# A change to a kernel

A Trainium2 kernel in Tile. Each change is traced through the code before it is run; then its result is given, and at the end why.

## The inputs

From the reference program:

~~~python
kernel_name = 'mk_cond_resid_d2_seqx_r2_135c8f'
~~~

The reference program's inputs, by name, type and shape:

~~~text
x: float32 [64, 128, 2048]
itok_B_0_15: int32 [64]
itok_B_78_3631: int32 [64]
L0_cond_weights: float32 [16, 128, 128]
L1_cond_log_dt: float32 [128]
L1_cond_C: float32 [128, 64, 2]
L1_cond_log_A_real: float32 [128, 64]
L1_cond_A_imag: float32 [128, 64]
L1_cond_D: float32 [128]
~~~

## The kernel

This version passes the check below.

~~~python
import math
from contextlib import ExitStack
import numpy as np
import concourse.bass as bass
import concourse.tile as tile
from concourse import mybir
from concourse._compat import with_exitstack
from concourse.masks import make_identity
F32 = mybir.dt.float32
I32 = mybir.dt.int32
AF = mybir.ActivationFunctionType
ALU = mybir.AluOpType
PSUM = bass.MemoryType.PSUM
DRAM = bass.MemoryType.DRAM
P = 128
MAGIC = 12582912.0
MAGIC12 = 3072.0
TWO_PI = 6.283185
INV_2PI = 1.0 / (2.0 * math.pi)
INV_2PI_HI = round(INV_2PI * 2**14) / 2**14
INV_2PI_LO = INV_2PI - INV_2PI_HI
LN2_HI = round(math.log(2.0) * 2**14) / 2**14
LN2_LO = math.log(2.0) - LN2_HI
LOG2E = 1.0 / math.log(2.0)
DRE, FHI, FLO, PHI = range(4)
AMP, NAMPX, LR, LI = range(4)
NPAR = 4
Q = 128
SEGS = (1024, 1024)
TP = 4
ATAN = [
    c / (4 * math.pi)
    for c in (
        0.9999993329,
        -0.3332985605,
        0.1994653599,
        -0.1390853351,
        0.0964200441,
        -0.0559098861,
        0.0218612288,
        -0.0040540580,
    )
]
def _weave(*chains):
    chains = list(chains)
    while chains:
        for chain in list(chains):
            if chain in chains and next(chain, chain) is chain:
                chains = [c for c in chains if c is not chain]
            yield
def _exp(V, out, x, k, ki):
    V.tensor_scalar(x, x, -87.0, 88.0, ALU.max, ALU.min)
    yield
    V.tensor_scalar(k, x, LOG2E, MAGIC, ALU.mult, ALU.add)
    yield
    V.tensor_scalar(k, k, MAGIC, None, ALU.subtract)
    yield
    V.scalar_tensor_tensor(x, k, -LN2_HI, x, ALU.mult, ALU.add)
    yield
    V.scalar_tensor_tensor(x, k, -LN2_LO, x, ALU.mult, ALU.add)
    yield
    V.tensor_scalar(out, x, 1.0 / math.factorial(8), None, ALU.mult)
    yield
    V.tensor_scalar(ki, k, 127.0, float(2**23), ALU.add, ALU.mult)
    for d in range(7, 0, -1):
        V.scalar_tensor_tensor(out, out, 1.0 / math.factorial(d), x, ALU.add, ALU.mult)
        yield
    V.scalar_tensor_tensor(out, out, 1.0, ki.bitcast(F32), ALU.add, ALU.mult)
    yield
class _Parameters:
    def __init__(self, nc, pool, psp, wk, ident, log_dt, c_in, log_a_real, a_imag):
        self.nc, self.V, self.psp, self.wk, self.ident = nc, nc.vector, psp, wk, ident
        N = self.N = a_imag.shape[1]
        self.pool = pool
        self.logs = self.new("logs", N + 1)
        nc.scalar.dma_start(self.logs[:, 0:1], log_dt.rearrange("(h o) -> h o", o=1))
        nc.scalar.dma_start(self.logs[:, 1 : N + 1], log_a_real)
        self.aim = self.new("aim")
        nc.scalar.dma_start(self.aim, a_imag)
        self.cc = pool.tile([P, N, 2], F32, tag="cc", name="cc")
        nc.scalar.dma_start(self.cc, c_in)
        self.exps = self.new("exps", N + 1)
        self.dre, self.dim = self.new("dre"), self.new("dim")
        self.fhi, self.flo = self.new("fhi"), self.new("flo")
        self.turns = pool.tile([P, 2, 2, N], F32, tag="turns", name="turns")
        self.trig = pool.tile([P, 2, 2, N], F32, tag="trig", name="trig")
        self.half = self.new("half")
        self.em, self.mag, self.den = self.new("em"), self.new("mag"), self.new("den")
        self.ar, self.ai = self.new("ar"), self.new("ai")
        self.gr, self.gi = self.new("gr"), self.new("gi")
        self.phi = pool.tile([P, 2, N], F32, tag="phi", name="phi")
        self.turn1 = pool.tile([P, 2, N], F32, tag="turn1", name="turn1")
    def new(self, name, n=None, dtype=F32):
        return self.pool.tile([P, n or self.N], dtype, tag=name, name=name)
    def rates(self):
        N, V = self.N, self.V
        yield from _exp(V, self.exps, self.logs, self.new("xl_k", N + 1), self.new("xl_ki", N + 1, I32))
        dt = self.exps[:, 0:1]
        V.tensor_scalar(self.dim, self.aim, dt, None, ALU.mult)
        yield
        V.tensor_scalar(self.dre, self.exps[:, 1 : N + 1], dt, -1.0, ALU.mult, ALU.mult)
        yield
    def frequencies(self):
        V, dim, fhi, flo, turns = self.V, self.dim, self.fhi, self.flo, self.turns
        hi, lo = self.new("hi"), self.new("lo")
        tk = self.pool.tile([P, 2, self.N], F32, tag="tk", name="tk")
        V.tensor_scalar(lo, dim, 4097.0, None, ALU.mult)
        yield
        V.tensor_scalar(fhi, dim, INV_2PI, MAGIC12, ALU.mult, ALU.add)
        V.tensor_tensor(hi, lo, dim, ALU.subtract)
        yield
        V.tensor_scalar(fhi, fhi, MAGIC12, None, ALU.subtract)
        V.tensor_tensor(hi, lo, hi, ALU.subtract)
        yield
        V.tensor_scalar(turns[:, 0, 0, :], fhi, 1.0, None, ALU.mult)
        V.tensor_scalar(turns[:, 0, 1, :], fhi, float(Q), None, ALU.mult)
        V.tensor_tensor(lo, dim, hi, ALU.subtract)
        yield
        V.scalar_tensor_tensor(flo, hi, INV_2PI_HI, fhi, ALU.mult, ALU.subtract)
        V.tensor_scalar(tk, turns[:, 0], MAGIC, MAGIC, ALU.add, ALU.subtract)
        yield
        V.scalar_tensor_tensor(flo, lo, INV_2PI_HI, flo, ALU.mult, ALU.add)
        V.tensor_tensor(turns[:, 0], turns[:, 0], tk, ALU.subtract)
        yield
        V.scalar_tensor_tensor(flo, dim, INV_2PI_LO, flo, ALU.mult, ALU.add)
        yield
        for i, steps in enumerate((1.0, float(Q))):
            V.scalar_tensor_tensor(turns[:, 0, i, :], flo, steps, turns[:, 0, i, :], ALU.mult, ALU.add)
        yield
        V.tensor_scalar(tk, turns[:, 0], MAGIC, MAGIC, ALU.add, ALU.subtract)
        yield
        V.tensor_tensor(turns[:, 0], turns[:, 0], tk, ALU.subtract)
        yield
        V.tensor_scalar(turns[:, 1], turns[:, 0], 0.25, None, ALU.add)
        yield
        V.tensor_scalar(tk, turns[:, 1], MAGIC, MAGIC, ALU.add, ALU.subtract)
        yield
        V.tensor_tensor(turns[:, 1], turns[:, 1], tk, ALU.subtract)
        yield
    def sines(self):
        self.nc.scalar.activation(self.trig, self.turns, AF.Sin, scale=TWO_PI)
        self.nc.scalar.activation(self.half, self.turns[:, 0, 0, :], AF.Sin, scale=TWO_PI / 2)
    def decays(self):
        V, x, em = self.V, self.new("x"), self.em
        V.tensor_scalar(x, self.dre, -32.0, 1.0 / 64, ALU.max, ALU.mult)
        yield
        V.tensor_scalar(em, x, 1.0 / math.factorial(9), None, ALU.mult)
        yield
        for d in range(8, 0, -1):
            V.scalar_tensor_tensor(em, em, 1.0 / math.factorial(d), x, ALU.add, ALU.mult)
            yield
        for _ in range(6):
            V.scalar_tensor_tensor(em, em, 2.0, em, ALU.add, ALU.mult)
            yield
    def inverse(self):
        V, are, aim = self.V, self.exps[:, 1 : self.N + 1], self.aim
        big, tmp, ar, ai, den = self.new("big"), self.new("tmp0"), self.ar, self.ai, self.den
        V.scalar_tensor_tensor(big, aim, -1.0, aim, ALU.mult, ALU.max)
        yield
        V.tensor_tensor(big, big, are, ALU.max)
        yield
        V.reciprocal(big, big)
        yield
        V.scalar_tensor_tensor(ar, are, -1.0, big, ALU.mult, ALU.mult)
        V.tensor_tensor(ai, aim, big, ALU.mult)
        yield
        V.tensor_tensor(den, ar, ar, ALU.mult)
        V.tensor_tensor(tmp, ai, ai, ALU.mult)
        yield
        V.tensor_tensor(den, den, tmp, ALU.add)
        yield
        V.reciprocal(den, den)
        yield
        V.tensor_tensor(den, den, big, ALU.mult)
        yield
    def decay_of_chunk(self):
        arg = self.new("arg")
        self.V.tensor_scalar(arg, self.dre, float(Q), None, ALU.mult)
        yield
        yield from _exp(self.V, self.mag, arg, self.new("xm_k"), self.new("xm_ki", None, I32))
    def gains(self):
        V, trig, half, em = self.V, self.trig, self.half, self.em
        zr, zi, nr, ni = self.new("zr"), self.new("zi"), self.new("nr"), self.new("ni")
        t1, t2, gr, gi = self.new("t1"), self.new("t2"), self.gr, self.gi
        V.tensor_tensor(half, half, half, ALU.mult)
        V.tensor_tensor(zr, em, trig[:, 1, 0, :], ALU.mult)
        V.scalar_tensor_tensor(zi, em, 1.0, trig[:, 0, 0, :], ALU.add, ALU.mult)
        V.scalar_tensor_tensor(zr, half, -2.0, zr, ALU.mult, ALU.add)
        cr, ci = self.cc[:, :, 0], self.cc[:, :, 1]
        V.tensor_tensor(t1, ci, zi, ALU.mult)
        V.tensor_tensor(ni, cr, zi, ALU.mult)
        V.tensor_tensor(nr, cr, zr, ALU.mult)
        V.tensor_tensor(t2, ci, zr, ALU.mult)
        V.tensor_tensor(nr, nr, t1, ALU.subtract)
        V.tensor_tensor(ni, ni, t2, ALU.add)
        V.tensor_tensor(gr, nr, self.ar, ALU.mult)
        V.tensor_tensor(t2, nr, self.ai, ALU.mult)
        V.tensor_tensor(t1, ni, self.ai, ALU.mult)
        V.tensor_tensor(gi, ni, self.ar, ALU.mult)
        V.tensor_tensor(gr, gr, t1, ALU.add)
        V.tensor_tensor(gi, gi, t2, ALU.subtract)
        V.tensor_tensor(gr, gr, self.den, ALU.mult)
        V.tensor_tensor(gi, gi, self.den, ALU.mult)
        yield
    def phases(self):
        V, gr, gi, phi = self.V, self.gr, self.gi, self.phi[:, 0, :]
        a, b, z, zz = self.new("a"), self.new("b"), self.new("z"), self.new("zz")
        sw, neg = self.new("sw"), self.new("neg")
        V.scalar_tensor_tensor(a, gr, -1.0, gr, ALU.mult, ALU.max)
        V.scalar_tensor_tensor(b, gi, -1.0, gi, ALU.mult, ALU.max)
        yield
        V.tensor_tensor(z, a, b, ALU.max)
        V.tensor_tensor(sw, b, a, ALU.is_gt)
        yield
        V.tensor_scalar(z, z, 1e-30, None, ALU.max)
        V.tensor_tensor(a, a, b, ALU.min)
        yield
        V.reciprocal(z, z)
        yield
        V.tensor_tensor(z, z, a, ALU.mult)
        yield
        V.tensor_tensor(zz, z, z, ALU.mult)
        V.tensor_scalar(neg, gr, 0.0, None, ALU.is_lt)
        yield
        V.tensor_scalar(phi, zz, ATAN[7], None, ALU.mult)
        yield
        for d in range(6, 0, -1):
            V.scalar_tensor_tensor(phi, phi, ATAN[d], zz, ALU.add, ALU.mult)
            yield
        V.scalar_tensor_tensor(phi, phi, ATAN[0], z, ALU.add, ALU.mult)
        yield
        for mirror, at in ((sw, 0.125), (neg, 0.25)):
            V.tensor_scalar(a, phi, -2.0, at, ALU.mult, ALU.add)
            yield
            V.tensor_tensor(a, a, mirror, ALU.mult)
            yield
            V.tensor_tensor(phi, phi, a, ALU.add)
            yield
        V.tensor_scalar(a, gi, 0.0, -2.0, ALU.is_lt, ALU.mult)
        yield
        V.scalar_tensor_tensor(phi, a, 1.0, phi, ALU.add, ALU.mult)
        yield
        V.tensor_scalar(self.phi[:, 1, :], phi, 0.25, None, ALU.add)
        yield
    def phase_sines(self):
        self.nc.scalar.activation(self.turn1, self.phi, AF.Sin, scale=TWO_PI)
    def sizes(self):
        V, gr, gi = self.V, self.gr, self.gi
        sin, cos = self.turn1[:, 0, :], self.turn1[:, 1, :]
        self.wr, self.wi = self.new("wr"), self.new("wi")
        p, q, self.amp = self.new("p"), self.new("q"), self.new("amp")
        V.tensor_tensor(p, sin, sin, ALU.mult)
        V.tensor_tensor(q, sin, cos, ALU.mult)
        yield
        V.tensor_scalar(p, p, -4.0, 2.0, ALU.mult, ALU.add)
        V.scalar_tensor_tensor(q, q, 4.0, gi, ALU.mult, ALU.mult)
        yield
        V.tensor_tensor(p, p, gr, ALU.mult)
        yield
        V.tensor_tensor(self.amp, p, q, ALU.add)
        yield
        V.tensor_tensor(self.wr, self.amp, cos, ALU.mult)
        V.scalar_tensor_tensor(self.wi, self.amp, -1.0, sin, ALU.mult, ALU.mult)
        yield
    def steps_of_chunk(self):
        self.lr, self.li = self.new("lr"), self.new("li")
        self.V.tensor_tensor(self.lr, self.mag, self.trig[:, 1, 1, :], ALU.mult)
        self.V.tensor_tensor(self.li, self.mag, self.trig[:, 0, 1, :], ALU.mult)
        yield
    def spread(self, name, *rows):
        N, V = self.N, self.V
        out = self.pool.tile([P, 4, 2, N], F32, tag=name, name=name)
        for i, (src, scale) in enumerate(rows):
            V.tensor_scalar(out[:, i], src.unsqueeze(1).to_broadcast([P, 2, N]), scale, None, ALU.mult)
        return out
    def lay(self, name, rows, n, to, swapped=None):
        ps = self.psp.tile([P, 4, P], F32, tag="tr", name=name, bufs=2)
        for k in range(n):
            self.nc.tensor.transpose(ps[:, k, :], rows[:, k].rearrange("p a n -> p (a n)"), self.ident)
        for f in range(2):
            lanes = slice(f * self.N, (f + 1) * self.N)
            got = ps[lanes, 0:n, :].rearrange("p k (j f d) -> p f k j d", f=2, d=2)
            self.V.tensor_copy(to(lanes, f, n), got[:, f])
            if swapped is not None:
                self.V.tensor_copy(to(lanes, f, n)[:, swapped], got[:, 1 - f, swapped])
    def row(self, table, r0):
        return lambda lanes, f, n: table[lanes, r0 : r0 + n, :].rearrange("p k (j d) -> p k j d", d=2)
    def weight(self, lanes, f, n):
        return self.wk[lanes, 0:n, :, f].rearrange("p k (j d) -> p k j d", d=2)
@with_exitstack
def cond_resid_ssm_kernel(
    ctx: ExitStack,
    tc: tile.TileContext,
    x: bass.AP,
    cond: bass.AP,
    length: bass.AP,
    weights: bass.AP,
    log_dt: bass.AP,
    c_in: bass.AP,
    log_a_real: bass.AP,
    a_imag: bass.AP,
    d_in: bass.AP,
    out: bass.AP,
):
    nc = tc.nc
    ctx.enter_context(tc.manual_schedule())
    B, C, L = x.shape
    S = weights.shape[0]
    N = a_imag.shape[1]
    NS = len(SEGS)
    SL = SEGS[0]
    HL = SL // 2
    KK = HL // Q
    NQ = 2 * KK
    BK = 512
    NP = C // 2
    GP = 8 // KK
    NG = NP // GP
    CG = 2 * GP
    NT = NP // TP
    NE = Q + 1
    KP = 2 * Q
    assert sum(SEGS) == L and set(SEGS) == {SL} and KK == 4
    assert C == P == Q and B == P // 2 and N == P // 2 and TP * Q == BK
    I8 = mybir.dt.uint8
    const = ctx.enter_context(tc.tile_pool(name="const", bufs=1))
    tab = ctx.enter_context(tc.tile_pool(name="tab", bufs=1))
    big = ctx.enter_context(tc.tile_pool(name="big", bufs=10))
    s0 = ctx.enter_context(tc.tile_pool(name="s0", bufs=4))
    dram = ctx.enter_context(tc.tile_pool(name="dram", bufs=1, space=DRAM))
    psp = ctx.enter_context(tc.tile_pool(name="psp", bufs=1, space=PSUM))
    scr = [dram.tile([P, C, HL], F32, tag=f"scr{s}", name=f"scr{s}") for s in range(NS)]
    kpad = dram.tile([C, KP], F32, tag="kpad", name="kpad")
    btd = dram.tile([NG, P, GP * 4 * N], F32, tag="btd", name="btd")
    carry = dram.tile([NP, P, 2, B], F32, tag="carry", name="carry")
    ci = const.tile([1, B], I32, tag="ci", name="ci")
    wres = const.tile([P, S, C], F32, tag="wres", name="wres")
    ident = const.tile([P, P], F32, tag="ident", name="ident")
    ptab = const.tile([P, NPAR, NP], F32, tag="ptab", name="ptab")
    mask = const.tile([P, NS, HL], I8, tag="mask", name="mask")
    xbs, w1s = {}, {}
    BT = 2
    QB = SL // BK
    AHEAD = 9
    WAHEAD = 3
    def fetch(s, n):
        xbs[s, n] = big.tile([P, BT, SL], F32, tag="x", name=f"xb_{s}_{n}")
        src = x[n * BT : (n + 1) * BT, :, s * SL : (s + 1) * SL]
        nc.sync.dma_start(xbs[s, n], src.rearrange("b c t -> c b t"))
    def weigh(s, b):
        w1s[s, b] = s0.tile([P, C], F32, tag="w1", name=f"w1_{s}_{b}")
        at = nc.values_load(
            ci[:, b : b + 1],
            engines=(mybir.EngineType.Pool,),
            min_val=0,
            max_val=S - 1,
            skip_runtime_bounds_check_because="it is clamped above",
        )
        nc.gpsimd.tensor_copy(w1s[s, b], wres[:, bass.ds(at, 1), :].rearrange("p s d -> p (s d)"))
    def project(s, b, q, ps, n_banks=1):
        n, r = divmod(b, BT)
        own = xbs[s, n][:, r, :]
        for k in range(n_banks):
            cols = slice((q + k) * BK, (q + k + 1) * BK)
            nc.tensor.matmul(ps[:, k], w1s[s, b], own[:, cols], start=True, stop=True)
        cols = slice(q * BK, (q + n_banks) * BK)
        nc.scalar.copy(own[:, cols], ps.rearrange("p k t -> p (k t)"))
        if q + n_banks == QB:
            to = scr[s].rearrange("(f b) c t -> b c f t", f=2)[b]
            nc.scalar.dma_start(to, own.rearrange("c (f t) -> c f t", f=2))
            del w1s[s, b]
            if r == BT - 1:
                del xbs[s, n]
    def batch0(b):
        if b % BT == 0 and b // BT + AHEAD < B // BT:
            fetch(0, b // BT + AHEAD)
        if b + WAHEAD < B:
            weigh(0, b + WAHEAD)
        project(0, b, 0, psp.tile([P, QB, BK], F32, tag="y", name=f"p0_0_{b}", bufs=2), QB)
    V = nc.vector
    es = [tab.tile([P, TP, 2, NE], F32, tag=f"e{g}", name=f"e_{g}") for g in range(NT)]
    def par_of(row, g, i):
        return gtab[:, row, g * TP + i : g * TP + i + 1]
    def exps(g):
        for i in range(TP):
            nc.scalar.activation(es[g][:, i, 0, :], steps, AF.Exp, scale=par_of(DRE, g, i))
    early = tc.tile_pool(name="early", bufs=1)
    earlies = early.__enter__()
    gtab = earlies.tile([P, NPAR, NP], F32, tag="gtab", name="gtab")
    wk = earlies.tile([P, 2, NP, 2], F32, tag="wk", name="wk")
    drow = earlies.tile([2, NP], F32, tag="drow", name="drow")
    quarter = earlies.tile([P, 1], F32, tag="quarter", name="quarter")
    steps = earlies.tile([P, NE], F32, tag="steps", name="steps")
    with tc.tile_pool(name="setup", bufs=1) as setup:
        craw = setup.tile([1, B], I32, tag="craw", name="craw")
        nc.scalar.dma_start(craw, cond.rearrange("(o b) -> o b", o=1))
        nc.sync.dma_start(wres, weights.rearrange("s c d -> c s d"))
        par = _Parameters(nc, setup, psp, wk, ident, log_dt, c_in, log_a_real, a_imag)
        make_identity(nc, ident)
        for n in range(AHEAD):
            fetch(0, n)
        cf = setup.tile([1, B], F32, tag="cf", name="cf")
        ck = setup.tile([1, B], F32, tag="ck", name="ck")
        V.memset(quarter, math.pi / 2)
        V.memset(wk, 0.0)
        zero = setup.tile([P, Q], F32, tag="zero", name="zero")
        V.memset(zero, 0.0)
        V.tensor_copy(cf, craw)
        V.tensor_scalar(ck, cf, 0.0, float(S), ALU.is_lt, ALU.mult)
        V.tensor_tensor(cf, cf, ck, ALU.add)
        V.tensor_scalar(cf, cf, 0.0, float(S - 1), ALU.max, ALU.min)
        V.tensor_copy(ci, cf)
        V.tensor_tensor(wres, wres, ident.unsqueeze(1).to_broadcast([P, S, C]), ALU.add)
        for b in range(WAHEAD):
            weigh(0, b)
        li = setup.tile([P, 1], I32, tag="li", name="li")
        with nc.allow_non_contiguous_dma(reason="128 gains and 64 lengths"):
            nc.scalar.dma_start(
                drow.rearrange("c (j d) -> c j d", d=2), d_in.rearrange("(j c d) -> c j d", c=2, d=2)
            )
            for f in range(2):
                nc.scalar.dma_start(li[f * B : (f + 1) * B, :], length.rearrange("(b o) -> b o", o=1))
        nc.scalar.dma_start(kpad[:, Q:KP], zero)
        stepi = setup.tile([P, NE], I32, tag="stepi", name="stepi")
        ti = setup.tile([P, HL], I32, tag="ti", name="ti")
        nc.gpsimd.iota(stepi, [[-1, NE]], base=Q, channel_multiplier=0)
        nc.gpsimd.iota(ti, [[1, HL]], base=0, channel_multiplier=0)
        def run(chain, n=None):
            for _ in chain if n is None else zip(range(n), chain):
                pass
        lf = setup.tile([P, 1], F32, tag="lf", name="lf")
        tf = setup.tile([P, HL], F32, tag="tf", name="tf")
        def masks():
            V.tensor_scalar(drow, drow, 1.0, None, ALU.add)
            V.tensor_copy(lf, li)
            V.tensor_copy(steps, stepi)
            yield
            V.tensor_copy(tf, ti)
            yield
            V.tensor_scalar(tf[B:P], tf[B:P], float(HL), None, ALU.add)
            yield
            for s in range(NS):
                if s:
                    V.tensor_scalar(tf, tf, float(SL), None, ALU.add)
                    yield
                V.tensor_scalar(mask[:, s, :], tf, lf, None, ALU.is_lt)
                yield
        run(par.rates())
        freq = par.frequencies()
        others = _weave(par.decays(), par.decay_of_chunk(), par.inverse())
        run(_weave(freq, others), 32)
        run(freq)
        rows = par.spread("rows1", (par.dre, 1.0), (par.fhi, 1.0), (par.flo, 1.0))
        run(others, 12)
        for b in range(3):
            batch0(b)
        par.sines()
        run(others)
        batch0(3)
        par.lay("ppar_1", rows, 3, par.row(gtab, DRE))
        run(par.gains())
        phases = _weave(par.phases(), masks(), par.steps_of_chunk())
        for b in range(4, 10):
            batch0(b)
            run(phases, 12)
            if b >= 6:
                exps(b - 6)
        run(phases)
        rows = par.spread("rows2", (par.phi[:, 0, :], 1.0))
        par.phase_sines()
        par.lay("ppar_2", rows, 1, par.row(gtab, PHI))
        run(par.sizes())
        batch0(10)
        rows = par.spread("rows3", (par.amp, 1.0), (par.amp, -1.0), (par.lr, 1.0), (par.li, 1.0))
        batch0(11)
        par.lay("ppar_3", rows, 4, par.row(ptab, AMP), swapped=1)
        rows = par.spread("rows4", (par.wr, 1.0), (par.wi, 1.0))
        par.lay("ppar_4", rows, 2, par.weight)
    ts, ks = {}, {}
    tmp = tc.tile_pool(name="tmp", bufs=1)
    tmps = tmp.__enter__()
    def angles(g):
        t = ts[g] = tmps.tile([P, 2, TP, NE], F32, tag="t", name=f"t_{g}", bufs=4)
        a, r = t[:, 0], t[:, 1]
        for i in range(TP):
            V.tensor_scalar(a[:, i, :], steps, par_of(FHI, g, i), None, ALU.mult)
            yield
        V.tensor_scalar(r, a, MAGIC, MAGIC, ALU.add, ALU.subtract)
        yield
        V.tensor_tensor(a, a, r, ALU.subtract)
        yield
        for i in range(TP):
            V.tensor_scalar(r[:, i, :], steps, par_of(FLO, g, i), par_of(PHI, g, i), ALU.mult, ALU.add)
            yield
        V.tensor_tensor(a, a, r, ALU.add)
        yield
        V.tensor_scalar(r, a, MAGIC, MAGIC, ALU.add, ALU.subtract)
        yield
        V.tensor_tensor(a, a, r, ALU.subtract)
        yield
        V.scalar_tensor_tensor(r, a, -1.0, a, ALU.mult, ALU.max)
        later(2, sines, g)
        if g % 4 == 3 and g + 1 < NT:
            for k in range(4):
                later(2 + (k + 1) // 2, exps, g + 1 + k)
        yield
    def sines(g):
        nc.scalar.activation(ts[g][:, 0], ts[g][:, 0], AF.Sin, scale=TWO_PI)
        nc.scalar.activation(ts[g][:, 1], ts[g][:, 1], AF.Sin, bias=quarter, scale=-TWO_PI)
    def products(g):
        V.tensor_tensor(es[g][:, :, 1, :], ts[g][:, 0], es[g][:, :, 0, :], ALU.mult)
        yield
        V.tensor_tensor(es[g][:, :, 0, :], ts[g][:, 1], es[g][:, :, 0, :], ALU.mult)
        del ts[g]
        for lag, step in ((3, lags), (4, keep_lags), (6, gain_lags), (8, store_lags)):
            later(lag, step, g)
        yield
    def lags(g):
        pk = ks[g] = psp.tile([2, TP, Q], F32, tag="tr", name=f"pk_{g}", bufs=2)
        for i in range(TP):
            for part in range(2):
                w = wk[:, part, g * TP + i, :]
                nc.tensor.matmul(pk[:, i, :], w, es[g][:, i, part, 1:NE], start=(part == 0), stop=(part == 1))
    def keep_lags(g):
        krow = tmps.tile([2, TP, Q], F32, tag="krow", name=f"krow_{g}", bufs=3)
        nc.scalar.copy(krow, ks[g])
        ks[g] = krow
    def gain_lags(g):
        last = ks[g][:, :, Q - 1]
        V.tensor_tensor(last, last, drow[:, g * TP : (g + 1) * TP], ALU.add)
    def store_lags(g):
        h0 = 2 * g * TP
        nc.gpsimd.dma_start(kpad[h0 : h0 + 2 * TP, 0:Q].rearrange("(p c) q -> c p q", c=2), ks.pop(g))
    SPAN = 28
    pieces = [(s, b, q) for s in range(1, NS) for b in range(B) for q in range(QB)]
    FILL = 12
    begun = told = done = 0
    def due(i):
        return min(len(pieces), FILL + (len(pieces) - FILL) * (i + 1) // SPAN)
    def some(n):
        nonlocal done
        for s, b, q in pieces[done : done + n]:
            weights_for(done + WAHEAD * QB + 1)
            project(s, b, q, psp.tile([P, 1, BK], F32, tag="tr", name=f"p0_{s}_{b}_{q}", bufs=2))
            done += 1
    def fetches(n):
        nonlocal begun
        while begun < min(n + BT * QB, len(pieces)):
            fetch(pieces[begun][0], pieces[begun][1] // BT)
            begun += BT * QB
    def weights_for(n):
        nonlocal told
        while told < min(n, len(pieces)):
            weigh(*pieces[told][:2])
            told += QB
    plan = {}
    def later(lag, step, g):
        plan.setdefault(now + lag, []).append((step, g))
    def tables():
        for g in range(NT + 2):
            if g < NT:
                yield from angles(g)
            elif g > NT:
                yield from [None] * 12
            if g >= 2:
                yield from products(g - 2)
    making = tables()
    for now in range(12, B + 9):
        if now < B:
            batch0(now)
        for step, g in plan.pop(now, ()):
            step(g)
        for _ in range(6):
            next(making, None)
        if now == 60:
            fetches(FILL)
    assert not plan and next(making, None) is None
    tmp.__exit__(None, None, None)
    early.__exit__(None, None, None)
    s1 = ctx.enter_context(tc.tile_pool(name="s1", bufs=2))
    xs, us, ss, bts, tts, ys = {}, {}, {}, {}, {}, {}
    half = [slice(0, B), slice(B, P)]
    NI = NS * NG
    def seg(i):
        return divmod(i, NG)
    def load(i):
        s, g = seg(i)
        xs[i] = big.tile([P, CG, HL], F32, tag="x", name=f"x_{i}")
        nc.sync.dma_start(xs[i], scr[s][:, g * CG : (g + 1) * CG, :])
    def toeplitz(i):
        s, g = seg(i)
        tts[i] = s1.tile([P, CG, Q], F32, tag="tt", name=f"tt_{i}")
        row = kpad[g * CG : (g + 1) * CG, :]
        nc.gpsimd.dma_start(tts[i], bass.AP(row.tensor, row.offset, [[1, P], [KP, CG], [1, Q]]))
    def input_weights(i):
        s, g = seg(i)
        bts[i] = s1.tile([P, GP, 4, N], F32, tag="bt", name=f"bt_{i}")
        if s > 0:
            nc.sync.dma_start(bts[i].rearrange("p d k m -> p (d k m)"), btd[g])
            return
        pb = psp.tile([P, GP, 4, N], F32, tag="tr", name=f"pb_{i}", bufs=2)
        for d in range(GP):
            pair = g * GP + d
            for part in range(2):
                to = pb[:, d, part : 4 - part : 3 - 2 * part, :]
                nc.tensor.transpose(to, es[pair // TP][:, pair % TP, part, 1:NE], ident)
        nc.scalar.copy(bts[i], pb)
    def keep_weights(i):
        s, g = seg(i)
        if s == 0 and NS > 1:
            nc.sync.dma_start(btd[g], bts[i].rearrange("p d k m -> p (d k m)"))
    def channel(n):
        return n % 2 * 2 + n // 2
    def turn(i, n):
        c = channel(n)
        u = s1.tile([P, KK, P], F32, tag="u", name=f"u_{i}_{n}", bufs=CG + 2)
        tr = psp.tile([P, KK, P], F32, tag="tr", name=f"tr_{i}_{n}", bufs=2)
        for k in range(KK):
            nc.tensor.transpose(tr[:, k, :], xs[i][:, c, k * Q : (k + 1) * Q], ident)
        nc.scalar.copy(u, tr)
        us[i, n] = u
    def states(i):
        s, g = seg(i)
        ss[i] = s1.tile([P, GP, 3, KK + 1, 2, B], F32, tag="s", name=f"s_{i}", bufs=2)
        first = ss[i][:, :, :, 0, 0, :]
        if s == 0:
            nc.gpsimd.memset(first, 0.0)
        else:
            for d in range(GP):
                nc.gpsimd.dma_start(first[:, d, 0:2], carry[g * GP + d])
    def inputs(i, n):
        s, g = seg(i)
        d, c = divmod(n, 2)
        nv = BK - B if s == NS - 1 else BK
        v = psp.tile([P, BK], F32, tag="v", name=f"v_{i}_{n}", bufs=2)
        w = bts[i][:, d, 2 * c : 2 * c + 2, :].rearrange("p k m -> p (k m)")
        nc.tensor.matmul(v[:, 0:nv], w, us[i, n].rearrange("p k r -> p (k r)")[:, 0:nv], start=True, stop=True)
        for part, row in ((0, AMP), (1, NAMPX)):
            lanes = half[c ^ part]
            own = ss[i][half[c], d, part, 1:, :, :].rearrange("p k f b -> p (k f b)")
            amp = ptab[lanes, row, g * GP + d : g * GP + d + 1]
            nc.scalar.activation(own[:, 0:nv], v[lanes, 0:nv], AF.Copy, scale=amp)
    def scan(i, lo, hi):
        s, g = seg(i)
        st = ss[i]
        def times(row, new, src, own, d):
            pair = g * GP + d
            factor = ptab[:, row, pair : pair + 1]
            nc.vector.scalar_tensor_tensor(new[:, d, 0:2], src, factor, own[:, d, 0:2], ALU.mult, ALU.add)
        for m in range(max(lo, 1 if s == 0 else 0), min(hi, NQ if s < NS - 1 else NQ - 1)):
            f, k = divmod(m, KK)
            old, own = st[:, :, :, k, f, :], st[:, :, :, k + 1, f, :]
            new = st[:, :, :, 0, 1, :] if m == KK - 1 else own
            for d in range(GP):
                times(LR, new, old[:, d, 0:2], own, d)
                if d == 0:
                    nc.vector.tensor_scalar(old[:, :, 2], old[:, :, 0], -1.0, None, ALU.mult)
            for d in range(GP):
                times(LI, new, old[:, d, 1:3], new, d)
    def carry_on(i):
        s, g = seg(i)
        if s < NS - 1:
            for d in range(GP):
                nc.gpsimd.dma_start(carry[g * GP + d], ss[i][:, d, 0:2, KK, 1, :])
    def inside(i, n):
        if n % 2 == 0:
            ys[i, n // 2] = psp.tile([P, 2, KK, Q], F32, tag="y", name=f"y_{i}_{n}", bufs=2)
        y = ys[i, n // 2][:, n % 2]
        u = us.pop((i, n))
        for k in range(KK):
            nc.tensor.matmul(
                y[:, k, :], u[:, k, :], tts[i][:, n, :], start=(k == 0), stop=False, skip_group_check=True
            )
    def outputs(i, d):
        s, g = seg(i)
        pair = g * GP + d
        st = ss[i]
        e = es[pair // TP]
        for k in range(KK):
            for part in range(2):
                for c in range(2):
                    nc.tensor.matmul(
                        ys[i, d][:, c, k, :],
                        st[half[c], d, part, k, :, :].rearrange("p f b -> p (f b)"),
                        e[half[c], pair % TP, part, 0:Q],
                        start=False,
                        stop=(part == 1),
                        skip_group_check=True,
                    )
        keep_k = mask[:, s, :].rearrange("r (k t) -> r k t", k=KK)
        nc.vector.copy_predicated(
            xs[i][:, d::2, :].rearrange("r c (k t) -> r c k t", k=KK),
            keep_k.unsqueeze(1).to_broadcast([P, 2, KK, Q]),
            ys.pop((i, d))[:, :, :, ::-1],
        )
    def store(i):
        s, g = seg(i)
        for f in range(2):
            t0 = s * SL + f * HL
            nc.sync.dma_start(out[:, g * CG : (g + 1) * CG, t0 : t0 + HL], xs[i][half[f]])
        del xs[i]
    def iteration(i):
        nxt = i + 1 < NI
        if i + 2 < NI and seg(i + 2)[0] > 0:
            input_weights(i + 2)
        if i + 3 < NI:
            load(i + 3)
        fetches(due(i + 1))
        if nxt:
            toeplitz(i + 1)
            if seg(i + 1)[0] == 0:
                input_weights(i + 1)
            states(i + 1)
        quota = due(i) - done
        for n in range(CG):
            if nxt:
                turn(i + 1, n)
            if nxt and n > 0:
                inputs(i + 1, n - 1)
            if i >= 0:
                inside(i, n)
            some(quota * (n + 1) // CG - quota * n // CG)
        if i > 0:
            store(i - 1)
        if i >= 0:
            carry_on(i)
        if nxt:
            inputs(i + 1, CG - 1)
            keep_weights(i + 1)
            scan(i + 1, 0, 2 if seg(i + 1)[0] == 0 else 1)
        for d in range(GP):
            if i >= 0:
                outputs(i, d)
            if nxt and d == 0:
                scan(i + 1, 2, 3) if seg(i + 1)[0] == 0 else scan(i + 1, 1, 2)
        if nxt:
            scan(i + 1, 3 if seg(i + 1)[0] == 0 else 2, NQ)
    load(0)
    load(1)
    some(8)
    for i in range(-1, NI):
        iteration(i)
    store(NI - 1)
_INS = [
    "x",
    "itok_B_0_15",
    "itok_B_78_3631",
    "L0_cond_weights",
    "L1_cond_log_dt",
    "L1_cond_C",
    "L1_cond_log_A_real",
    "L1_cond_A_imag",
    "L1_cond_D",
]
def kernel(**inputs):
    import concourse.bacc as bacc
    from concourse.bass_utils import run_bass_kernel_spmd
    nc = bacc.Bacc("TRN2", target_bir_lowering=False, num_devices=1)
    arrays, args = {}, []
    for name in _INS:
        a = np.ascontiguousarray(inputs[name])
        arrays[f"in_{name}_dram"] = a
        args.append(nc.dram_tensor(f"in_{name}_dram", a.shape, mybir.dt.from_np(a.dtype), kind="ExternalInput").ap())
    shape = arrays["in_x_dram"].shape
    args.append(nc.dram_tensor("out_0_dram", shape, F32, kind="ExternalOutput").ap())
    with tile.TileContext(nc) as tc:
        cond_resid_ssm_kernel(tc, *args)
    r = run_bass_kernel_spmd(nc, [arrays], core_ids=[0])
    return r.results[0]["out_0_dram"]
~~~

## The check

Each version is built for the chip and then run in the instruction-level simulator with its race detector on. The run must end, and the outputs must be finite and agree with the reference within bounds. A version can fail by a data race, a semaphore race, a deadlock, NaN or inf, wrong values, a read of memory that it has not written, or a refusal by the build. The simulator fills memory that was never written with NaN and refuses most reads of bytes that still belong to an earlier tile. Tile gives a tile its slot at its first write; tiles of one tag take their slots in the order in which the code first writes them, while other ready work may be reordered; a deadlock over slots is found when the kernel is built.

## Change 1, to the kernel above

~~~diff
--- before.py
+++ after.py
@@ -320,6 +320,8 @@
     NT = NP // TP
     NE = Q + 1
     KP = 2 * Q
+    NR = 32
+    NL = 25
     assert sum(SEGS) == L and set(SEGS) == {SL} and KK == 4
     assert C == P == Q and B == P // 2 and N == P // 2 and TP * Q == BK
     I8 = mybir.dt.uint8
@@ -331,6 +333,7 @@
     psp = ctx.enter_context(tc.tile_pool(name="psp", bufs=1, space=PSUM))
     scr = [dram.tile([P, C, HL], F32, tag=f"scr{s}", name=f"scr{s}") for s in range(NS)]
     kpad = dram.tile([C, KP], F32, tag="kpad", name="kpad")
+    dbyrow = dram.tile([C], F32, tag="dbyrow", name="dbyrow")
     btd = dram.tile([NG, P, GP * 4 * N], F32, tag="btd", name="btd")
     carry = dram.tile([NP, P, 2, B], F32, tag="carry", name="carry")
     ci = const.tile([1, B], I32, tag="ci", name="ci")
@@ -388,7 +391,9 @@
     earlies = early.__enter__()
     gtab = earlies.tile([P, NPAR, NP], F32, tag="gtab", name="gtab")
     wk = earlies.tile([P, 2, NP, 2], F32, tag="wk", name="wk")
-    drow = earlies.tile([2, NP], F32, tag="drow", name="drow")
+    dcol = earlies.tile([P, NT // 4], F32, tag="dcol", name="dcol")
+    some_l = earlies.tile([P, NL], F32, tag="some_l", name="some_l")
+    pick = earlies.tile([P, TP, Q], F32, tag="pick", name="pick")
     quarter = earlies.tile([P, 1], F32, tag="quarter", name="quarter")
     steps = earlies.tile([P, NE], F32, tag="steps", name="steps")
     with tc.tile_pool(name="setup", bufs=1) as setup:
@@ -415,9 +420,11 @@
             weigh(0, b)
         li = setup.tile([P, 1], I32, tag="li", name="li")
         with nc.allow_non_contiguous_dma(reason="128 gains and 64 lengths"):
-            nc.scalar.dma_start(
-                drow.rearrange("c (j d) -> c j d", d=2), d_in.rearrange("(j c d) -> c j d", c=2, d=2)
+            nc.gpsimd.dma_start(
+                dbyrow.rearrange("(j d c) -> j d c", d=2, c=2), d_in.rearrange("(j c d) -> j d c", c=2, d=2)
             )
+            for i in range(TP):
+                nc.gpsimd.dma_start(dcol[i * NR : (i + 1) * NR, :], dbyrow.rearrange("(h r) -> r h", r=NR))
             for f in range(2):
                 nc.scalar.dma_start(li[f * B : (f + 1) * B, :], length.rearrange("(b o) -> b o", o=1))
         nc.scalar.dma_start(kpad[:, Q:KP], zero)
@@ -425,13 +432,34 @@
         ti = setup.tile([P, HL], I32, tag="ti", name="ti")
         nc.gpsimd.iota(stepi, [[-1, NE]], base=Q, channel_multiplier=0)
         nc.gpsimd.iota(ti, [[1, HL]], base=0, channel_multiplier=0)
+        lint = setup.tile([P, NL], I32, tag="lint", name="lint")
+        by16 = setup.tile([P, TP, 8, 16], I32, tag="by16", name="by16")
+        by1 = setup.tile([P, TP, 8, 16], I32, tag="by1", name="by1")
+        lane = setup.tile([P, 1], I32, tag="lane", name="lane")
+        lanef = setup.tile([P, 1], F32, tag="lanef", name="lanef")
+        nc.gpsimd.iota(lint[:, 0:8], [[16, 8]], base=0, channel_multiplier=0)
+        nc.gpsimd.iota(lint[:, 8:24], [[1, 16]], base=0, channel_multiplier=0)
+        nc.gpsimd.iota(lint[:, 24:25], [[0, 1]], base=Q, channel_multiplier=0)
+        nc.gpsimd.iota(lane, [[0, 1]], base=0, channel_multiplier=1)
+        nc.gpsimd.iota(by16, [[NR, TP], [-1, 8], [0, 16]], base=7, channel_multiplier=0)
+        nc.gpsimd.iota(by1, [[NR, TP], [0, 8], [-1, 16]], base=8 + 15, channel_multiplier=0)
         def run(chain, n=None):
             for _ in chain if n is None else zip(range(n), chain):
                 pass
         lf = setup.tile([P, 1], F32, tag="lf", name="lf")
         tf = setup.tile([P, HL], F32, tag="tf", name="tf")
         def masks():
-            V.tensor_scalar(drow, drow, 1.0, None, ALU.add)
+            V.tensor_scalar(dcol, dcol, 1.0, None, ALU.add)
+            V.tensor_copy(some_l, lint)
+            V.tensor_copy(lanef, lane)
+            yield
+            picked = pick.rearrange("p i q -> p (i q)")
+            V.tensor_scalar(picked, by16.rearrange("p i a b -> p (i a b)"), lanef, None, ALU.is_equal)
+            yield
+            V.scalar_tensor_tensor(
+                picked, by1.rearrange("p i a b -> p (i a b)"), lanef, picked, ALU.is_equal, ALU.add
+            )
+            yield
             V.tensor_copy(lf, li)
             V.tensor_copy(steps, stepi)
             yield
@@ -479,58 +507,77 @@
     ts, ks = {}, {}
     tmp = tc.tile_pool(name="tmp", bufs=1)
     tmps = tmp.__enter__()
+    parts = tmps.tile([P, NP, NR], F32, tag="parts", name="parts")
+    whole = tmps.tile([P, NP, NL], F32, tag="whole", name="whole")
+    last = tmps.tile([P, NP, 1], F32, tag="last", name="last")
+    def partial_angles(k):
+        own = parts[:, :, 0:NL]
+        by_l = some_l.unsqueeze(1).to_broadcast([P, NP, NL])
+        def of(row, n):
+            return gtab[:, row, :].unsqueeze(2).to_broadcast([P, NP, n])
+        if k == 0:
+            nc.gpsimd.memset(parts, 0.0)
+            V.tensor_tensor(own, of(FHI, NL), by_l, ALU.mult)
+            V.tensor_scalar(whole, own, MAGIC, MAGIC, ALU.add, ALU.subtract)
+        elif k == 1:
+            V.tensor_tensor(own, own, whole, ALU.subtract)
+            V.tensor_tensor(whole, of(FLO, NL), by_l, ALU.mult)
+        else:
+            V.tensor_tensor(own, own, whole, ALU.add)
+            V.tensor_tensor(parts[:, :, 0:8], parts[:, :, 0:8], of(PHI, 8), ALU.add)
+            V.tensor_tensor(parts[:, :, 24:25], parts[:, :, 24:25], of(PHI, 1), ALU.add)
+            V.tensor_scalar(last, parts[:, :, 24:25], MAGIC, MAGIC, ALU.add, ALU.subtract)
+            V.tensor_tensor(last, parts[:, :, 24:25], last, ALU.subtract)
+    def turn_parts(g):
+        ps[g] = psp.tile([P, P], F32, tag="tr", name=f"pa_{g}", bufs=2)
+        nc.tensor.transpose(ps[g], parts[:, g * TP : (g + 1) * TP, :].rearrange("p i r -> p (i r)"), ident)
+    def keep_parts(g):
+        a = tmps.tile([P, P], F32, tag="a", name=f"a_{g}", bufs=2)
+        nc.scalar.copy(a, ps[g])
+        ps[g] = a
+    def add_parts(g):
+        a = ps[g]
+        ps[g] = psp.tile([P, TP, Q], F32, tag="v", name=f"pt_{g}", bufs=2)
+        nc.tensor.matmul(
+            ps[g].rearrange("p i q -> p (i q)"), a, pick.rearrange("p i q -> p (i q)"), start=True, stop=True
+        )
     def angles(g):
-        t = ts[g] = tmps.tile([P, 2, TP, NE], F32, tag="t", name=f"t_{g}", bufs=4)
+        t = ts[g] = tmps.tile([P, 2, TP, NE], F32, tag="t", name=f"t_{g}", bufs=3)
         a, r = t[:, 0], t[:, 1]
-        for i in range(TP):
-            V.tensor_scalar(a[:, i, :], steps, par_of(FHI, g, i), None, ALU.mult)
-            yield
-        V.tensor_scalar(r, a, MAGIC, MAGIC, ALU.add, ALU.subtract)
-        yield
-        V.tensor_tensor(a, a, r, ALU.subtract)
-        yield
-        for i in range(TP):
-            V.tensor_scalar(r[:, i, :], steps, par_of(FLO, g, i), par_of(PHI, g, i), ALU.mult, ALU.add)
-            yield
-        V.tensor_tensor(a, a, r, ALU.add)
-        yield
-        V.tensor_scalar(r, a, MAGIC, MAGIC, ALU.add, ALU.subtract)
-        yield
-        V.tensor_tensor(a, a, r, ALU.subtract)
-        yield
-        V.scalar_tensor_tensor(r, a, -1.0, a, ALU.mult, ALU.max)
-        later(2, sines, g)
-        if g % 4 == 3 and g + 1 < NT:
-            for k in range(4):
-                later(2 + (k + 1) // 2, exps, g + 1 + k)
-        yield
+        V.tensor_scalar(r[:, :, 1:NE], ps[g], MAGIC, MAGIC, ALU.add, ALU.subtract)
+        V.tensor_tensor(a[:, :, 1:NE], ps.pop(g), r[:, :, 1:NE], ALU.subtract)
+        V.tensor_copy(a[:, :, 0:1], last[:, g * TP : (g + 1) * TP, :])
+        V.tensor_scalar(r.bitcast(I32), a.bitcast(I32), 0x7FFFFFFF, None, ALU.bitwise_and)
     def sines(g):
         nc.scalar.activation(ts[g][:, 0], ts[g][:, 0], AF.Sin, scale=TWO_PI)
         nc.scalar.activation(ts[g][:, 1], ts[g][:, 1], AF.Sin, bias=quarter, scale=-TWO_PI)
     def products(g):
         V.tensor_tensor(es[g][:, :, 1, :], ts[g][:, 0], es[g][:, :, 0, :], ALU.mult)
-        yield
         V.tensor_tensor(es[g][:, :, 0, :], ts[g][:, 1], es[g][:, :, 0, :], ALU.mult)
         del ts[g]
-        for lag, step in ((3, lags), (4, keep_lags), (6, gain_lags), (8, store_lags)):
-            later(lag, step, g)
-        yield
     def lags(g):
-        pk = ks[g] = psp.tile([2, TP, Q], F32, tag="tr", name=f"pk_{g}", bufs=2)
-        for i in range(TP):
-            for part in range(2):
-                w = wk[:, part, g * TP + i, :]
-                nc.tensor.matmul(pk[:, i, :], w, es[g][:, i, part, 1:NE], start=(part == 0), stop=(part == 1))
+        pk = ks[g] = psp.tile([P, Q], F32, tag="tr", name=f"pk_{g}", bufs=2)
+        pairs = slice(g // 4 * 16, g // 4 * 16 + 16)
+        for part in range(2):
+            for i in range(TP):
+                w = wk[:, part, pairs, :].rearrange("p k c -> p (k c)")
+                nc.tensor.matmul(
+                    pk[i * NR : (i + 1) * NR, :], w, es[g][:, i, part, 1:NE], start=(part == 0), stop=(part == 1)
+                )
     def keep_lags(g):
-        krow = tmps.tile([2, TP, Q], F32, tag="krow", name=f"krow_{g}", bufs=3)
+        krow = tmps.tile([P, Q], F32, tag="krow", name=f"krow_{g}", bufs=3)
         nc.scalar.copy(krow, ks[g])
         ks[g] = krow
     def gain_lags(g):
-        last = ks[g][:, :, Q - 1]
-        V.tensor_tensor(last, last, drow[:, g * TP : (g + 1) * TP], ALU.add)
+        at = ks[g][:, Q - 1 : Q]
+        V.tensor_tensor(at, at, dcol[:, g // 4 : g // 4 + 1], ALU.add)
     def store_lags(g):
         h0 = 2 * g * TP
-        nc.gpsimd.dma_start(kpad[h0 : h0 + 2 * TP, 0:Q].rearrange("(p c) q -> c p q", c=2), ks.pop(g))
+        to = kpad[h0 : h0 + 2 * TP, 0:Q].rearrange("(i c) q -> c i q", c=2)
+        krow = ks.pop(g)
+        for c in range(2):
+            r0 = g % 4 * 8 + c
+            nc.gpsimd.dma_start(to[c], krow[r0 : r0 + 3 * 34 + 1 : 34, :])
     SPAN = 28
     pieces = [(s, b, q) for s in range(1, NS) for b in range(B) for q in range(QB)]
     FILL = 12
@@ -553,28 +600,34 @@
         while told < min(n, len(pieces)):
             weigh(*pieces[told][:2])
             told += QB
-    plan = {}
-    def later(lag, step, g):
-        plan.setdefault(now + lag, []).append((step, g))
-    def tables():
-        for g in range(NT + 2):
-            if g < NT:
-                yield from angles(g)
-            elif g > NT:
-                yield from [None] * 12
-            if g >= 2:
-                yield from products(g - 2)
-    making = tables()
-    for now in range(12, B + 9):
-        if now < B:
-            batch0(now)
-        for step, g in plan.pop(now, ()):
-            step(g)
-        for _ in range(6):
-            next(making, None)
+    ps = {}
+    FIRST = 15
+    STEPS = {
+        12: store_lags,
+        10: gain_lags,
+        8: keep_lags,
+        7: lags,
+        6: products,
+        4: sines,
+        3: angles,
+        2: add_parts,
+        1: keep_parts,
+        0: turn_parts,
+    }
+    for now in range(12, B):
+        batch0(now)
+        if now < FIRST:
+            partial_angles(now - 12)
+        if now < 18:
+            exps(2 * now - 20)
+            exps(2 * now - 19)
+        for lag, step in STEPS.items():
+            g, odd = divmod(now - FIRST - lag, 2)
+            if not odd and 0 <= g < NT:
+                step(g)
         if now == 60:
             fetches(FILL)
-    assert not plan and next(making, None) is None
+    assert not ps and not ts and not ks
     tmp.__exit__(None, None, None)
     early.__exit__(None, None, None)
     s1 = ctx.enter_context(tc.tile_pool(name="s1", bufs=2))
@@ -693,12 +746,12 @@
             keep_k.unsqueeze(1).to_broadcast([P, 2, KK, Q]),
             ys.pop((i, d))[:, :, :, ::-1],
         )
-    def store(i):
-        s, g = seg(i)
-        for f in range(2):
+    def store(i, d=None):
+        s, g = seg(i)
+        own = slice(0, CG) if d is None else slice(d, CG, 2)
+        for f, queue in ((0, nc.sync), (1, nc.sync if d is None else nc.scalar)):
             t0 = s * SL + f * HL
-            nc.sync.dma_start(out[:, g * CG : (g + 1) * CG, t0 : t0 + HL], xs[i][half[f]])
-        del xs[i]
+            queue.dma_start(out[:, g * CG : (g + 1) * CG, t0 : t0 + HL][:, own], xs[i][half[f], own])
     def iteration(i):
         nxt = i + 1 < NI
         if i + 2 < NI and seg(i + 2)[0] > 0:
@@ -731,6 +784,8 @@
         for d in range(GP):
             if i >= 0:
                 outputs(i, d)
+            if not nxt:
+                store(i, d)
             if nxt and d == 0:
                 scan(i + 1, 2, 3) if seg(i + 1)[0] == 0 else scan(i + 1, 1, 2)
         if nxt:
@@ -740,7 +795,6 @@
     some(8)
     for i in range(-1, NI):
         iteration(i)
-    store(NI - 1)
 _INS = [
     "x",
     "itok_B_0_15",
~~~

### Trace

1. The hunks, in order.
 - Constants `NR = 32`, `NL = 25`.
 - DRAM tile `dbyrow` of 128 floats.
 - In `early`: `drow` goes; `dcol` [128,4], `some_l` [128,25] and `pick` [128,4,128] come.
 - The gain load becomes two DMA stages on the GpSimd queue.
 - Setup gains `lint`, `by16`, `by1`, `lane`, `lanef` and six iotas; `masks()` builds `some_l`, `lanef` and `pick`.
 - `tmps` gains `parts`, `whole`, `last`, `a`; `t` drops to 3 buffers. PSUM tags `tr` and `v` are used for angles.
 - `lags` writes 128 rows of one bank; `krow`, `gain_lags` and `store_lags` follow that layout.
 - `plan`/`later`/`tables` give way to `STEPS`.
 - `store` takes `d`; the last iteration stores per pair; the final `store(NI - 1)` and `del xs[i]` go.

2. Gains. Before, `drow[c, 2j+d]` held `d_in[4j+2c+d]`. Now `dbyrow[4j+2d+c]` takes `d_in[4j+2c+d]`, so with pair p=2j+d the entry 2p+c is the same gain. `dcol[32i+r, h]` reads `dbyrow[32h+r]`, which is pair 16h+r//2, c=r%2. Both stages go through tiles, so Tile sees the write and the four reads of `dbyrow`; DMA order on one queue is not relied on. The one-dimensional DRAM tile is unusual. No printed line refuses it, and the Trainium skill does not say.

3. Lag rows. `lags` at g contracts 16 pairs starting at 16(g//4), giving 32 columns; copy i lands in partitions 32i to 32i+31. The wanted pair 4g+i is column 2(4(g%4)+i)+c, so its row is 34i+8(g%4)+c. `krow[r0 : r0 + 3 * 34 + 1 : 34, :]` with r0=8(g%4)+c gives four rows. For g=0, c=0: 0, 34, 68, 102. For g=15, c=1: 25, 59, 93, 127, with slice end 128. The destination `to[c]` is [4,128], matching. `dcol[:, g // 4]` adds gain 32h+r at row 32i+r, the right channel. The other rows hold finite products nobody stores. The stepped partitions sit in dim 0 and in a DMA, not in a compute operand.

4. Does interleaving four accumulation groups in one bank lose sums? Order is part 0 for i=0..3 with `start`, then part 1 for i=0..3. By the Trainium skill's PSUM page a first matmul clears bits over the bank times the quadrants written, and groups in different quadrants are independent. Each output is exactly one quadrant. The operands span all 128 rows, so no two row tiles meet in the bank, and output starts 0/32/64/96 are legal column tiles by the skill's TensorE page. Whether the group check is per quadrant or per bank is not printed; a small risk stays.

5. The selector. `lint` holds 16k (0..7), 0..15, then 128. `by16` at (i,a,b) is 32i+7-a; `by1` is 32i+23-b. For q=16a+b the lag is 127-q = 16(7-a)+(15-b). Row 7-a holds 16(7-a) and row 8+(15-b) holds 15-b. At q=0: rows 7 and 23, 112+15=127, as `steps[1]`. At q=127: rows 0 and 8, giving 0. Row 24 is never selected and rows 25..31 must be finite: `nc.gpsimd.memset(parts, 0.0)` writes them before the VectorE writes of `own`. Integer inputs compared with an fp32 pointer scalar convert on load; values stay under 128.

6. Angle arithmetic. k=0 forms FHI·l and its rounding; k=1 subtracts and makes FLO·l in `whole`; k=2 adds it, then adds PHI to entries 0..7 and 24 only. Each sum takes one of 0..7 and one of 8..23, so PHI enters once. FHI is a multiple of 2^-12 (from `MAGIC12`), so the products are exact. The transpose gives (i r) by lane; `add_parts` uses it as lhsT, so the output is lane by (i q), 512 fp32, one bank. In `angles` the columns 1..128 come from PSUM and column 0 from `last`, all 129 written. The subtraction has one PSUM input and one SBUF input, as allowed.

7. Is the absolute value legal? `V.tensor_scalar(r.bitcast(I32), a.bitcast(I32), 0x7FFFFFFF, None, ALU.bitwise_and)` is a bit operation over int32 on both sides. The Trainium skill's page on DVE operands has an immediate in raw-bit mode as a raw 32-bit pattern. The sign bit clears and the cosine argument π/2−2π|a| is as before.

8. Producers of `steps` and `pick`. `steps` moves to the fourth chunk of `masks()`. By b=6 there have been three runs of up to 12 `next` calls over three chains, so `exps(0)` comes after the write. `pick` and `some_l` are complete after `run(phases)`, well before now=12. `gtab` PHI is filled by `ppar_2` before the loop.

9. Schedule. For group g: turn 15+2g, keep 16, add 17, angles 18, sines 19, products 21, lags 22, keep_lags 23, gain 25, store 27 (each +2g). For g=0 the calls at 15..27 find `partial_angles` done at 12..14. g=7 stores at 41; g=15 at 57, below 64, so the dictionaries empty and the assertion holds. `exps` covers groups 4..15 at now 12..17; group 15 is needed at 51.

10. Slots. `t` lives from 18 to 21 (+2g): at most two live of three. `krow` at 23, 25, 27: at 27 the dict runs `store_lags(0)` before `keep_lags(2)`, so three suffice. `tr` is drained one trip later by `keep_parts` or `keep_lags`; at 23 `keep_lags(0)` precedes `turn_parts(4)`. `v` goes from `add_parts` to `angles` one trip later. Every release precedes the new first write in program order, so no cycle appears. PSUM stays 2+4+2 banks.

11. Space. `tmps` was 4·4128+3·2048=22656 bytes; it is now 8192+6400+256+1024+12384+1536=29792. `early` grows by about 2 KiB and setup by about 4.2 KiB. The setup phase is then about 34 KB and the tmp phase about 30 KB above shared pools, while the unchanged `s1` phase takes 2·2048+2·2048+6·2048+2·15360=51200 on top of the same shared pools without the 5 KB of `early`. The limiting phase is unchanged.

12. Stores. Iteration 63 has `nxt` false: `store(62)` runs whole, then `outputs(63, d)` and `store(63, d)` for d=0,1. `copy_predicated` writes `xs[i][:, d::2, :]` and the store reads `slice(d, CG, 2)`: the same channels 0,2 then 1,3. The two halves use separate queues to disjoint time ranges. Dropping `del xs[i]` keeps a Python reference only; `ss` and `tts` are never deleted either, and releases depend on accessors.

13. Weighing. No data fault was found. The riskiest new access is the four-quadrant accumulation in `lags`, closed by `pk[i * NR : (i + 1) * NR, :]` being exactly one quadrant each. What remains is possible refusal over the group check or the 1-D DRAM tile. The forecast is a pass.

Verdict before the run: it passes the check (chance of passing: 81 in 100).

### Result

The version deadlocked.

~~~text
DeadlockException: Deadlock detected!
Tile li_410 (needed by I-412, InstTensorTensor from kernel.py::268) is waiting for a slot of tag 'li' (without tag= or offset=, a tile's tag is its name) of pool 'setup' (bufs=1); all of that tag's slots are held by li_190.
Tile p0_0_9_508 (needed by I-509, InstMatmult from kernel.py::368) is waiting for a slot of tag 'y' of pool 'psp' (bufs=2); all of that tag's slots are held by p0_0_7_478, p0_0_8_494.
Tile w1_0_13_539 (needed by I-543, InstTensorCopy from kernel.py::362) is waiting for a slot of tag 'w1' of pool 's0' (bufs=4); all of that tag's slots are held by w1_0_10_473, w1_0_11_489, w1_0_12_503, w1_0_9_448.
Tile xb_0_13_487 (needed by I-488, InstDMACopy from kernel.py::352) is waiting for a slot of tag 'x' of pool 'big' (bufs=10); all of that tag's slots are held by xb_0_10_322, xb_0_11_386, xb_0_12_446, xb_0_3_151, xb_0_4_153, xb_0_5_155, xb_0_6_157, xb_0_7_159, xb_0_8_161, xb_0_9_300.
If the tiles on a line above must be live at the same time, raise bufs= for their tag or give some of them another tag.
  line 820, in kernel: with tile.TileContext(nc) as tc:
~~~

## Why change 1 failed

Another version passed the same check. Against the failing version:

~~~diff
--- before.py
+++ after.py
@@ -418,15 +418,15 @@
         V.tensor_tensor(wres, wres, ident.unsqueeze(1).to_broadcast([P, S, C]), ALU.add)
         for b in range(WAHEAD):
             weigh(0, b)
-        li = setup.tile([P, 1], I32, tag="li", name="li")
+        lens = setup.tile([P, 1], I32, tag="lens", name="lens")
         with nc.allow_non_contiguous_dma(reason="128 gains and 64 lengths"):
-            nc.gpsimd.dma_start(
-                dbyrow.rearrange("(j d c) -> j d c", d=2, c=2), d_in.rearrange("(j c d) -> j d c", c=2, d=2)
-            )
+            by_row, by_channel = dbyrow.rearrange("(j d c) -> c j d", d=2, c=2), d_in.rearrange("(j c d) -> c j d", c=2, d=2)
+            for c in range(2):
+                nc.gpsimd.dma_start(by_row[c], by_channel[c])
             for i in range(TP):
                 nc.gpsimd.dma_start(dcol[i * NR : (i + 1) * NR, :], dbyrow.rearrange("(h r) -> r h", r=NR))
             for f in range(2):
-                nc.scalar.dma_start(li[f * B : (f + 1) * B, :], length.rearrange("(b o) -> b o", o=1))
+                nc.scalar.dma_start(lens[f * B : (f + 1) * B, :], length.rearrange("(b o) -> b o", o=1))
         nc.scalar.dma_start(kpad[:, Q:KP], zero)
         stepi = setup.tile([P, NE], I32, tag="stepi", name="stepi")
         ti = setup.tile([P, HL], I32, tag="ti", name="ti")
@@ -460,7 +460,7 @@
                 picked, by1.rearrange("p i a b -> p (i a b)"), lanef, picked, ALU.is_equal, ALU.add
             )
             yield
-            V.tensor_copy(lf, li)
+            V.tensor_copy(lf, lens)
             V.tensor_copy(steps, stepi)
             yield
             V.tensor_copy(tf, ti)
~~~

Two tiles use tag `li` in pool `setup` (`bufs=1`). One is the length tile, `li = setup.tile([P, 1], I32, tag="li", name="li")`. The other comes from `self.new("li")` in `steps_of_chunk`, whose pool is that same `setup`.

The second tile gets its slot at its first write, which needs the length tile released after its last reader, `V.tensor_copy(lf, li)`. That rule comes from Tile's slot semantics and the message.

`_weave(par.phases(), masks(), par.steps_of_chunk())` advances each chain once per round. In the passing kernel the `lf` copy stood in the first chunk of `masks()`: the second `next`, before the write to `self.li` at the third.

The change puts three chunks ahead of it, so the copy falls at the tenth. The VectorE write I-412 then waits for `li_190`, whose reader comes later in program order. The kernel enters `tc.manual_schedule()`, and the deadlock shows that the copy was not moved ahead: a cycle.

The other lines likely follow. `steps` is written behind the block, `exps(0)` needs it on ScalarE, and so the copies from batch 7 on wait behind it and keep `y` and `x` slots, while the batch 9 matmul, without a `y` slot, keeps its `w1` slot.

The repair renames the length tile to `lens` in its allocation, its DMA and the `lf` copy. Each tile then has its own tag, which cures the fault. The per-channel split of the gain DMA does not bear on it; whether it is needed alone was not run.

On a chip. The build stops while the instructions are being ordered, so no program exists and nothing reaches a chip.

The trace in hindsight. Step 8 fell short, though what it states holds. It noted that "`steps` moves to the fourth chunk of `masks()`" and, for that move, checked only the reader `exps(0)` of `steps`. The line beside it, `V.tensor_copy(lf, li)`, moved by the same three chunks, and nobody asked what its old place had guarded.

Step 10 then concluded "Every release precedes the new first write in program order, so no cycle appears" after counting only `t`, `krow`, `tr` and `v`, and none of the tags in `setup`; for `li` the statement is false.

The printed code shows the clash: `self.new` uses the name as tag, `_Parameters` receives `setup`, and `steps_of_chunk` calls `self.new("li")`. Counting `next` calls gives the write at 3 and the read at 10.

Step 13's ranking and forecast fall with this. The recounted numbers in steps 2, 3, 9 and 11 hold.

To carry over. When a change moves the last read of a tile later in woven code, look for another tile of the same tag and pool, including tags made from names in a helper. With one buffer, check that this read still precedes the other tile's first write.
